# A change to a kernel

A Trainium2 kernel in raw Bass for eight cores. Each change is traced through the code before it is run; then its result is given, and at the end why.

## The inputs

From the reference program:

~~~python
kernel_name = 'mk_seq_preln_d1_jaxref_1024_17a599'
~~~

The reference program's inputs, by name, type and shape, before any split over the cores:

~~~text
L0_attn_x: float32 [8, 2048, 1024]
L0_attn_W_in: float32 [4096, 1024]
L0_attn_A_log: float32 [2048, 16]
L0_attn_W_B: float32 [16, 2048]
L0_attn_W_C: float32 [16, 2048]
L0_attn_W_dt: float32 [2048, 2048]
L0_attn_b_dt: float32 [2048]
L0_attn_D: float32 [2048]
L0_attn_output_gate: float32 [1]
L0_attn_W_out: float32 [1024, 2048]
L0_ffn_w_gate: float32 [4096, 1024]
L0_ffn_w_up: float32 [4096, 1024]
L0_ffn_w_down: float32 [1024, 4096]
~~~

## The kernel

This version passes the check below. Parts that the changes do not touch are left out, as marked.

~~~python
import contextlib
import numpy as np
import concourse.bass as bass
import concourse.mybir as mybir
from concourse.bass_utils import run_bass_kernel_spmd
F32 = mybir.dt.float32
F16 = mybir.dt.float16
BF16 = mybir.dt.bfloat16
FP8 = mybir.dt.float8e4
ALU = mybir.AluOpType
ACTF = mybir.ActivationFunctionType
AXX = mybir.AxisListType.X
L, D, E, N, II = 2048, 1024, 2048, 16, 4096
CH, NCH = 512, 4
EC, DC = E // 128, D // 128
SL = EC * N
END = NCH * SL
BEGIN, STOP = -80, END + 170
EPS = 1e-5
MAGIC = 12582912.0
MAGIC16 = 1536.0
CAP = 30.0
RA, RH, RC = 6, 6, 6
RF, RI = 5, 3
def spread(start, width, items):
    return [(start + i * width // len(items), it) for i, it in enumerate(items)]
def o_parts(p):
    return [(("o", p, h, d), s) for h in range(2) for d in range(2) for s in range(4)]
def gu_parts(p, halves):
    out = []
    for pairs in halves:
        for ic in range(8):
            for h in pairs:
                for kind in "gu":
                    out += [((kind, p, ic, 2 * h + i), 0) for i in range(2)]
    return out
def d_parts(p, h):
    return [(("d", p, h, d), s) for d in range(2) for s in range(8)]
def xz_parts(ch):
    return ([(("x", ch, c), 0) for c in range(EC)]
            + [(("z", ch, c), 0) for c in range(EC)])
def dt_parts(ch, c):
    return [(("dt", ch, c), s) for s in range(2)]
def stage_parts(ch):
# ... lines 45 to 55 left out
    for c in range(EC):
        ahead = ch * EC + c + 2
        items = dt_parts(ahead // EC, ahead % EC) if ahead < NCH * EC else []
        if ch == 0 and c % 2 == 1:
            items += [(("z", 0, j), 0) for j in (c, c + 1) if j < EC]
        rest = ffn[:nf[c]]
        ffn = ffn[nf[c]:]
        more = xz[:nx[c]]
        xz = xz[nx[c]:]
        if c == 13 and ch + 1 < NCH:
            more = more + [(("bc", ch + 1), s) for s in range(2)]
        if c == 14 and ch + 1 < NCH:
            more = more + [(("bt", ch + 1), 0)]
        out += spread(t0 + c * N, N, items + more + rest)
    return out
def first_parts():
    out = [(-50 + 2 * c, (("x", 0, c), 0)) for c in range(EC)]
    out += [(-18, (("bc", 0), 0)), (-17, (("bc", 0), 1)), (-15, (("bt", 0), 0))]
    for c in range(2):
        out += [(-13 + 2 * c + s, q) for s, q in enumerate(dt_parts(0, c))]
    return out + [(-8, (("z", 0, 0), 0))]
def last_parts():
    p = NCH - 1
    out = [(END + 8 + i + i // 8 * 6, q) for i, q in enumerate(o_parts(p))]
    out += [(END + 36 + i, q) for i, q in enumerate(gu_parts(p, [(0,), (1,)]))]
    out += [(END + 114 + i, q) for i, q in enumerate(d_parts(p, 0))]
    out += [(END + 136 + i, q) for i, q in enumerate(d_parts(p, 1))]
    return out
PARTS = first_parts()
# ... lines 85 to 90 left out
FIRST, FINAL = {}, {}
# ... lines 92 to 94 left out
PARTNER = {}
# ... lines 96 to 98 left out
while _i < len(_zg):
    a, b = _zg[_i], _zg[_i + 1] if _i + 1 < len(_zg) else None
    if b is not None and a[0] == b[0] and _at[b] - _at[a] <= 4:
        PARTNER[b] = a
        _i += 1
    _i += 1
BANKS = 3
BANK, BEFORE = {}, {}
EVICT = {}
SILU = {}
_free = [(-10**6, None)] * BANKS
_timed, _now = [], -10**6
for _t, (_key, _s) in PARTS:
    _t = _now = max(_t, _now)
    if _s == FIRST[_key]:
        _n = 2 if _key[0] in "od" else 1
        _order = sorted(range(BANKS), key=lambda b: _free[b][0])[:_n]
        _t = _now = max(_t, *(_free[b][0] + 1 for b in _order))
        BANK[_key] = _order
        BEFORE[_key] = [_free[b][1] for b in _order]
# ... lines 119 to 131 left out
PARTS = _timed
ORD = {part: i + 1 for i, (_, part) in enumerate(PARTS)}
SLOT = {part: t for t, part in PARTS}
def ends(key):
    return SLOT[key, FINAL[key]]
def part_value(key):
    return ORD[key, FINAL[key]]
AT = {e: {} for e in ("pe", "act", "dve", "pool", "sp")}
def put(engine, t, *what):
    AT[engine].setdefault(t, []).append(what)
for _t, (_key, _s) in PARTS:
    put("pe", _t, _key, _s)
ACT_ORD, DVE_ORD = {}, {}
# ... lines 145 to 150 left out
ZNUM = {k: n for n, k in enumerate(q[0] for _, q in PARTS if q[0][0] == "z")}
for _key in FINAL:
# ... lines 153 to 160 left out
    elif _key[0] == "bt":
        for q in range(4):
            _c0 = (_key[1] - 1) * SL + 15 * N if _key[1] else -12
            put("dve", max(_c0 + 4 * q + 4, _t + 1), "diag", _key[1], q)
            put("sp", max(_c0 + 4 * q + 5, _t + 1), "cload", _key[1], q)
    elif _key[0] == "u":
        put("dve", _t + 1, "peak", _key)
# ... lines 168 to 182 left out
for _p in range(NCH):
    _t1 = EVICT["u", _p, 7, 1][1]
    _t2 = EVICT["u", _p, 7, 3][1]
    for _h, _t in ((0, _t1), (1, max(_t2, _t1 + 4))):
        put("dve", _t + 2, "qscale", _p, _h)
        for i in range(2):
# ... lines 189 to 192 left out
XT = []
# ... lines 194 to 199 left out
for _p in range(NCH):
# ... lines 201 to 204 left out
    for _h in range(2):
        _d1 = EVICT["d", _p, 0, 1][1]
        _t = EVICT["u", _p, 7, 3][1] + 4 if _h == 0 else _d1 + 3
        if _p == 0:
            _t = max(_t, SL + 11 * N + 11)
        XT += [("d", 4 * _p + 2 * _h + i, _t + i, 0) for i in range(2)]
XUSE = {(k, tg): i for i, (k, tg, _, _) in enumerate(XT)}
for _k, _tg, _t, _t2 in XT:
    put("sp", _t, "xload", _k, _tg)
    if _k == "n":
        put("dve", _t2, "stat", "n", _tg)
        put("act", _t2 + 1, "rstd", "n", _tg)
        put("dve", _t2 + 1, "ln1", _tg)
        put("sp", _t2 + 2, "xnstore", _tg)
put("sp", BEGIN + 12, "xnturn", 0)
put("sp", -40, "xnturn", 1)
put("sp", 14 * N + 8, "xnturn", 2)
put("sp", SL + 14 * N + 8, "xnturn", 3)
PREP = []
for _i, (_pass, _m, _j) in enumerate([(a, m, j) for a in ("abs", "tern") for m in range(2)
                                      for j in range(32)]):
    PREP.append((_pass, _m, _j, 2 * _i))
for _i, (_pass, _m, _j) in enumerate([(a, 2, j) for a in ("abs", "tern")
                                      for j in range(32)]):
    PREP.append((_pass, _m, _j, SL + 5 * N + 2 + (_i * 96) // 64 + (6 if _i >= 32 else 0)))
NP0 = 128
for _i, (_pass, _m, _j, _t) in enumerate(PREP):
    put("sp", _t - (4 if _i < NP0 else 2), "pload", _i)
    put("act", _t, _pass, _i)
    if _pass == "abs" and _j == 31:
        put("dve", _t + 1 if _m == 2 else _t, "psum", _m)
    if _pass == "tern":
        put("dve", _t + 1, "tern", _i)
        put("sp", _t + 2, "pstore", _i)
NB = sorted([(t2, "n", tg) for k, tg, _, t2 in XT if k == "n"]
            + [(t, w[0], 4 * w[1] + w[2]) for t, ws in AT["dve"].items() for w in ws
               if w[0] == "ln2"])
NBUSE = {(k, i): n for n, (_, k, i) in enumerate(NB)}
NB_TERN = sum(t < PREP[NP0 + 32][3] for t, _, _ in NB)
assert all(t < PREP[NP0 + 32][3] or t > PREP[-1][3] + 2 for t, _, _ in NB)
LN = {w[1:]: n for n, w in enumerate(
    w for t in sorted(AT["dve"]) for w in AT["dve"][t] if w[0] == "stat")}
for _p in range(NCH):
    for _g in range(4):
        _t = (_p + 1) * SL + (6 if _g == 3 else _g + (3 if _p == 0 else -6))
        put("sp", _t, "yload", _p, _g)
for _k in range(NCH * EC):
    put("dve", _k * N + N + 3, "yev", _k)
    put("pool", _k * N + N + 3, "gate", _k)
    put("sp", _k * N + N + 4, "ystore", _k)
    put("sp", _k * N + N - 2, "zload", _k)
CASTS = ([("x", i) for i in range(4)] + [("dt", 0), ("z", 0), ("dt", 1), ("dt", 2),
         ("z", 1), ("dt", 3), ("dt", 4), ("z", 2), ("dt", 5), ("z", 3), ("dt", 6),
         ("dt", 7), ("o", 0), ("o", 1)])
CAST = {c: i for i, c in enumerate(CASTS)}
for _i in range(len(CASTS)):
    put("pool", BEGIN + _i if _i < 8 else 4 + 6 * (_i - 8), "cast", _i)
def tile_of(key, s):
    kind = key[0]
    if kind == "dt":
        return "F", ("wdt", key[1], key[2])
    if kind == "o":
        return "F", ("wo", key[1], key[2], key[3], s)
    if kind in "gu":
        h = key[3] // 2 if key[1] == NCH - 1 else 0
        return "F", ("w" + kind, key[1], h, key[2])
    if kind == "d":
        return "F", ("wd", key[1], key[2], key[3], s // 2)
    if kind in "xz":
        return "I", ("w" + kind, key[1], key[2])
    return None, None
RING = {"F": [], "I": []}
WIDX, NEED, DONE = {}, {}, {}
for _t, (_key, _s) in PARTS:
    _r, _w = tile_of(_key, _s)
    if _r:
        if _w not in WIDX:
            WIDX[_w] = len(RING[_r])
            RING[_r].append(_w)
            NEED[_w] = _t
        DONE[_w] = (_t, ORD[_key, _s])
for _r, _size, _lead in (("F", RF, 24), ("I", RI, 20)):
    for _i, _w in enumerate(RING[_r]):
        _t = max(NEED[_w] - _lead, BEGIN + 14)
        if _w[0:2] == ("wd", 0):
            _t = max(_t, PREP[-1][3] + 3)
        if _i >= _size:
            _t = max(_t, DONE[RING[_r][_i - _size]][0] + 1)
        assert _t < NEED[_w], (_w, _t, NEED[_w])
        put("sp", _t, "wload", _r, _i)
for _eng, _table in (("act", ACT_ORD), ("dve", DVE_ORD)):
    _n = 0
    for _t in sorted(AT[_eng]):
        for _w in AT[_eng][_t]:
            if _w[0] == "evict":
                _n += 2 if _w[1][0] in "od" else 1
                _table[_w[1]] = _n
def exp_value(tau):
    t = tau // 2 * 2 - 4
    return tau + 1 + min(max(t // 2, 0), (END - SL) // 2)
def u_value(j):
    return j + 1 + max(0, j - 2)
def y_value(q):
    return q + 1 + min(q + 3, END // 2)
def build_program():
    nc = bass.Bass("TRN2", target_bir_lowering=False)
    def given(name, shape):
        return nc.dram_tensor(name, shape, F32, kind="ExternalInput").ap()
    x_in = given("x", [L, D])
    w_in = given("w_in", [32 * 128, 1024])
    w_dt = given("w_dt", [16 * 128, 2048])
    w_out = given("w_out", [8 * 128, 2048])
    w_ffn = [given("w_g", [1024, 4096]), given("w_u", [1024, 4096]),
             given("w_d", [1024, 4096])]
    w_bc = given("w_bc", [128, EC * 32])
    a_log = given("a_log", [128, SL])
    b_dt = given("b_dt", [128, EC])
    d_vec = given("d_vec", [128, EC])
    gate = given("gate", [1])
    out = nc.dram_tensor("out", [L, D], F32, kind="ExternalOutput").ap()
    def kept(name, shape, dtype):
        return nc.dram_tensor(name, shape, dtype).ap()
    win_s = kept("win_s", [32 * 128, 1024], BF16)
    wdt_s = kept("wdt_s", [16 * 128, 2048], BF16)
    wout_s = kept("wout_s", [8 * 128, 2048], BF16)
    wq_s = [kept(f"wq{i}_s", [1024, 4096], FP8) for i in range(3)]
    xn_s = kept("xn_s", [NCH, DC, CH, 128], BF16)
    iq_s = kept("iq_s", [2 * NCH, DC, 256, 128], BF16)
    q2_s = kept("q2_s", [2 * NCH, 32, 256, 128], BF16)
    w_s = kept("w_s", [NCH * EC, 4, 128, 128], BF16)
    sz_s = kept("sz_s", [NCH * EC, 128, CH], BF16)
    yb_s = kept("yb_s", [NCH, EC, 128, CH], BF16)
    bc_s = kept("bc_s", [NCH, 32, CH], BF16)
    x1_s = kept("x1_s", [L, D], F32)
    base = contextlib.ExitStack()
    def keep(name, shape, dtype, **k):
        return base.enter_context(nc.sbuf_tensor(name, shape, dtype, **k))
    def region(rows):
        with contextlib.ExitStack() as es:
            return [es.enter_context(nc.sbuf_tensor(n, s, d, is_transpose_dest=t))
                    for n, s, d, t in rows]
    xnF = keep("xnF", [128, DC * CH], BF16, is_transpose_dest=True)
    xqF = keep("xqF", [128, DC * CH], BF16, is_transpose_dest=True)
    wT = [keep(f"wT{i}", [128, CH], BF16, is_transpose_dest=True) for i in range(3)]
    xs = keep("xs", [128, 2 * EC * CH], BF16)
    dtb = keep("dtb", [128, 3 * CH], BF16)
    wv = keep("wv", [128, CH], BF16)
    szb = keep("szb", [128, 2 * CH], BF16)
    szev = keep("szev", [128, 2 * CH], BF16)
    a_t = keep("a_t", [128, RA * CH], F32)
    H_t = keep("H_t", [128, RH * CH], F32)
    hc = keep("hc", [128, RC * CH], BF16)
    diag = keep("diag", [128, 4 * N * 128], BF16)
    Cb = keep("Cb", [128, N * CH], BF16)
    ysum = keep("ysum", [128, CH], F32)
    yb = keep("yb", [128, 2 * CH], BF16)
    xt = keep("xt", [128, 2 * D], F32)
    xc = keep("xc", [128, D], F32)
    nb = keep("nb", [128, 2 * D], BF16)
    wF = keep("wF", [128, RF * 2048], BF16)
    wI = keep("wI", [128, RI * 1024], BF16)
    spt = keep("spt", [128, CH], F32)
    A_all = keep("A_all", [128, SL], F32)
    h_state = keep("h_state", [128, SL], F32)
    wbc = keep("wbc", [128, EC * 32], BF16)
    BCsb = keep("BCsb", [32, CH], BF16)
    BT = keep("BT", [128, 4 * N], BF16)
    ident = keep("ident", [128, 128], BF16)
    ones = keep("ones", [128, 128], F32)
    D_all = keep("D_all", [128, EC], F32)
    bdt = keep("bdt", [128, EC], F32)
    bcap = keep("bcap", [128, EC], F32)
    cst = keep("cst", [128, 4], F32)
    cols = keep("cols", [128, 8], F32)
    gcol = keep("gcol", [128, 2], F32)
    acc = keep("acc", [128, 96], F32)
    asum = keep("asum", [128, 1], F32)
    st = keep("st", [128, 16], F32)
    lnc = keep("lnc", [128, 4], F32)
    sgam = keep("sgam", [128, 16], F32)
    suam = keep("suam", [128, 16], F32)
    beta = keep("beta", [128, 16], F32)
    qsc = keep("qsc", [128, 16], F32)
    pk = keep("pk", [128, 32], F32)
    pkm = keep("pkm", [128, 4], F32)
    (gu,) = region([("gu", [128, 4 * II], BF16, False)])
    (q2F,) = region([("q2F", [128, 4 * II], BF16, True)])
    (ybr,) = region([("ybr", [128, EC * CH], BF16, False)])
    pf0, p16a, p8a = region([("pf0", [128, 4 * 1024], F32, False),
                             ("p16a", [128, 2 * 1024], BF16, False),
                             ("p8a", [128, 4 * 1024], FP8, False)])
    u_ps = base.enter_context(nc.psum_tensor("u_ps", [128, 2048], F32))
    y_ps = base.enter_context(nc.psum_tensor("y_ps", [128, CH], F32))
    ps = [base.enter_context(nc.psum_tensor(f"ps{i}", [128, CH], F32))
          for i in range(BANKS)]
    sem = nc.alloc_semaphore
    def sems(name, n):
        return [sem(f"{name}{i}") for i in range(n)]
    s_con, s_aexp, s_ident, s_ready = (sem(n) for n in ("con", "aexp", "ident", "ready"))
    s_cast = sems("cast", len(CASTS))
    s_wbc = sem("wbc_in")
    s_scan, s_exp, s_hc, s_uy = (sem(n) for n in ("scan", "exp", "hc", "uy"))
    s_part, s_actev, s_dveev = sem("part"), sem("actev"), sem("dveev")
    s_soft, s_w, s_wst, s_wt = sem("soft"), sem("wmul"), sem("wst"), sems("wt", 3)
# ... lines 409 to 423 left out
    def blk(t, i, w=CH):
        return t[:, i * w:(i + 1) * w]
    def u_tile(tau):
        pair = u_ps[:, tau // 2 % 2 * 1024:tau // 2 % 2 * 1024 + 1024]
        return pair.rearrange("p (t n) -> p t n", n=2)[:, :, tau % 2]
    def slots(engine):
        for t in range(BEGIN, STOP):
            yield t, AT[engine].get(t, [])
    def pbuf(i):
        return blk(pf0, i % 4, 1024) if i < NP0 else blk(xt, (i - NP0) % 2, D)
    def p16buf(i):
        if i < NP0:
            return blk(p16a, i % 2, 1024)
        return blk(nb, i % 2, D)
    def p8buf(i):
        if i < NP0:
            return blk(p8a, i % 4, 1024)
        return xc[:, :].bitcast(FP8)[:, i % 4 * 1024:i % 4 * 1024 + 1024]
    def sync_program(sp):
# ... lines 443 to 447 left out
        def x_free(i):
            if i < 2:
                return
            kind, tg = XT[i - 2][0:2]
            if kind == "n":
                sp.wait_ge(s_ln1, tg + 1)
            elif kind == "o":
                sp.wait_ge(s_x1st[i % 2], 16 * (tg // 2 + 1))
                sp.wait_ge(s_ln2, tg + 1)
            else:
                sp.wait_ge(s_outst[i % 2], 16 * (tg // 2 + 1))
        def x_load(kind, tg):
            i = XUSE[kind, tg]
            x_free(i)
            rows = slice(tg * 128, tg * 128 + 128)
            if kind == "d":
                sp.wait_ge(s_x1st[i % 2], 16 * (tg // 2 + 1))
                if tg < 4:
                    sp.wait_ge(s_pact, len(PREP))
                    sp.wait_ge(s_pdve, 96)
            src = x1_s if kind == "d" else x_in
            sp.dma_start(out=blk(xt, i % 2, D), in_=src[rows, :]
                         ).then_inc(s_xl[i % 2], 16)
        def xn_store(tg):
            n = NBUSE["n", tg]
            sp.wait_ge(s_ln1, tg + 1)
            sp.dma_start(out=xn_s[tg // 4, :, tg % 4 * 128:tg % 4 * 128 + 128, :]
                         .rearrange("d t j -> t d j"),
                         in_=blk(nb, n % 2, D).rearrange("t (d j) -> t d j", j=128)
                         ).then_inc(s_nbst[n % 2], 16)
        def xn_turn(ch):
            for tg in (4 * ch + 2, 4 * ch + 3):
                n = NBUSE["n", tg]
                sp.wait_ge(s_nbst[n % 2], 16 * (n // 2 + 1))
            if ch > 1:
                sp.wait_ge(s_part, part_value(("z", ch - 1, EC - 1)))
            dst = xqF if ch == 0 else xnF
            sp.dma_start(out=dst[:, :], in_=xn_s[ch].rearrange("d t j -> (d t) j"),
                         transpose=True).then_inc(s_xnF, 16)
# ... lines 487 to 524 left out
        def w_store(key):
            k = key[1] * EC + key[2]
            sp.wait_ge(s_w, k + 1)
            sp.dma_start(out=w_s[k].rearrange("b d t -> d b t"),
                         in_=wv[:, :].rearrange("d (b t) -> d b t", b=4)
                         ).then_inc(s_wst, 16)
        def w_turn(key):
            k = key[1] * EC + key[2]
            sp.wait_ge(s_wst, 16 * (k + 1))
            if k >= 3:
                sp.wait_ge(s_uy, u_value((k - 3) * 8 + 7))
            sp.dma_start(out=wT[k % 3][:, :], in_=w_s[k].rearrange("b d t -> (b d) t"),
                         transpose=True).then_inc(s_wt[k % 3], 16)
        def z_store(key):
            k, n = key[1] * EC + key[2], ZNUM[key]
            sp.wait_ge(s_actev, ACT_ORD[key])
            sp.dma_start(out=sz_s[k], in_=blk(szev, n % 2)).then_inc(s_szst[n % 2], 16)
        def z_load(k):
            n = ZNUM["z", k // EC, k % EC]
            sp.wait_ge(s_szst[n % 2], 16 * (n // 2 + 1))
            if k >= 2:
                sp.wait_ge(s_yb, k - 1)
            sp.dma_start(out=blk(szb, k % 2), in_=sz_s[k]).then_inc(s_szl[k % 2], 16)
        def bc_store(ch):
            sp.wait_ge(s_actev, ACT_ORD["bc", ch])
            sp.dma_start(out=bc_s[ch], in_=BCsb[:, :]).then_inc(s_bcst, 16)
        def c_load(ch, q):
            sp.wait_ge(s_bcst, 16 * (ch + 1))
            if ch > 0:
                sp.wait_ge(s_hc, ch * SL - N + 4 * q + 4)
            sp.dma_start(out=Cb[:, 4 * q * CH:(4 * q + 4) * CH]
                         .rearrange("p (n t) -> p n t", n=4),
                         in_=bc_s[ch, N + 4 * q:N + 4 * q + 4, :].partition_broadcast(128)
                         ).then_inc(s_cb[q], 16)
        def y_store(k):
            sp.wait_ge(s_yb, k + 1)
            sp.dma_start(out=yb_s[k // EC, k % EC], in_=blk(yb, k % 2)
                         ).then_inc(s_ybst[k % 2], 16)
# ... lines 563 to 576 left out
        def x1_store(p, b):
            tg = 4 * p + b
            i = XUSE["o", tg]
            sp.wait_ge(s_dveev, DVE_ORD["o", p, b // 2, 1])
            sp.dma_start(out=x1_s[tg * 128:tg * 128 + 128, :], in_=blk(xt, i % 2, D)
                         ).then_inc(s_x1st[i % 2], 16)
        def iq_store(p, b):
            tg = 4 * p + b
            n = NBUSE["ln2", tg]
            sp.wait_ge(s_ln2, tg + 1)
            sp.dma_start(out=iq_s[tg // 2, :, b % 2 * 128:b % 2 * 128 + 128, :]
                         .rearrange("d t j -> t d j"),
                         in_=blk(nb, n % 2, D).rearrange("t (d j) -> t d j", j=128)
                         ).then_inc(s_nbst[n % 2], 16)
        def iq_turn(p, h):
            for b in (2 * h, 2 * h + 1):
                n = NBUSE["ln2", 4 * p + b]
                sp.wait_ge(s_nbst[n % 2], 16 * (n // 2 + 1))
            if h == 0:
                if p > 0:
                    sp.wait_ge(s_part, part_value(("u", p - 1, 7, 3)))
                else:
                    sp.wait_ge(s_part, part_value(("z", 0, EC - 1)))
            sp.dma_start(out=blk(xqF, h, 2048),
                         in_=iq_s[2 * p + h].rearrange("d t j -> (d t) j"),
                         transpose=True).then_inc(s_xqF, 16)
        def q2_store(p, b):
            sp.wait_ge(s_q2, 4 * p + b + 1)
            sp.dma_start(out=q2_s[2 * p + b // 2, :, b % 2 * 128:b % 2 * 128 + 128, :]
                         .rearrange("k t j -> t k j"),
                         in_=blk(gu, b, II).rearrange("t (k j) -> t k j", j=128)
                         ).then_inc(s_q2st[b // 2], 16)
        def q2_turn(p, h, half):
            sp.wait_ge(s_q2st[h], 32 * (p + 1))
            at = h * 8192 + half * 4096
            sp.dma_start(out=q2F[:, at:at + 4096],
                         in_=q2_s[2 * p + h, 16 * half:16 * half + 16]
                         .rearrange("k t j -> (k t) j"),
                         transpose=True).then_inc(s_q2F[h], 16)
        def out_store(p, b):
            tg = 4 * p + b
            i = XUSE["d", tg]
            sp.wait_ge(s_dveev, DVE_ORD["d", p, b // 2, 1])
            sp.dma_start(out=out[tg * 128:tg * 128 + 128, :], in_=blk(xt, i % 2, D)
                         ).then_inc(s_outst[i % 2], 16)
        def p_load(i):
            m, j = PREP[i][1:3]
            if i < NP0:
                if i >= 4:
                    sp.wait_ge(s_pact, i - 3)
                    if PREP[i - 4][0] == "tern":
                        sp.wait_ge(s_p16, i - 4 - 64 + 1)
                s = s_pl0[i % 4]
            else:
                n = i - NP0
                if n == 0:
                    sp.wait_ge(s_ln2, 4)
                    for s in s_x1st:
                        sp.wait_ge(s, 32)
                if n >= 2:
                    sp.wait_ge(s_pact, i - 1)
                    if PREP[i - 2][0] == "tern":
                        sp.wait_ge(s_p16, i - 2 - 96 + 1)
                s = s_pl1[n % 2]
            rows = slice(j // 4 * 128, j // 4 * 128 + 128)
            sp.dma_start(out=pbuf(i),
                         in_=w_ffn[m][rows, j % 4 * 1024:j % 4 * 1024 + 1024]
                         ).then_inc(s, 16)
        def p_store(i):
            m, j = PREP[i][1:3]
            v = i - 64 if i < NP0 else i - 96
            sp.wait_ge(s_pdve, v + 1)
            rows = slice(j // 4 * 128, j // 4 * 128 + 128)
            s = s_pst0 if i < NP0 else s_pst1
            sp.dma_start(out=wq_s[m][rows, j % 4 * 1024:j % 4 * 1024 + 1024],
                         in_=p8buf(i)).then_inc(s[i % 4], 16)
        for t, work in slots("sp"):
            for w in work:
                if w[0] == "wload":
                    w_load(*w[1:])
                elif w[0] == "xload":
                    x_load(*w[1:])
                elif w[0] == "xnstore":
                    xn_store(w[1])
                elif w[0] == "xnturn":
                    xn_turn(w[1])
                elif w[0] == "wstore":
                    w_store(w[1])
                elif w[0] == "wturn":
                    w_turn(w[1])
                elif w[0] == "zstore":
                    z_store(w[1])
                elif w[0] == "zload":
                    z_load(w[1])
                elif w[0] == "bcstore":
                    bc_store(w[1][1])
                elif w[0] == "cload":
                    c_load(*w[1:])
                elif w[0] == "ystore":
                    y_store(w[1])
                elif w[0] == "yload":
                    y_load(*w[1:])
                elif w[0] == "x1store":
                    x1_store(*w[1:])
                elif w[0] == "iqstore":
                    iq_store(*w[1:])
                elif w[0] == "iqturn":
                    iq_turn(*w[1:])
                elif w[0] == "q2store":
                    q2_store(*w[1:])
                elif w[0] == "q2turn":
                    q2_turn(*w[1:])
                elif w[0] == "outstore":
                    out_store(*w[1:])
                elif w[0] == "pload":
                    p_load(w[1])
                else:
                    p_store(w[1])
        for s in s_outst:
            sp.wait_ge(s, 16 * 8)
    def gpsimd_program(gp):
        gp.memset(ident[:, :], 1.0)
        gp.drain()
        gp.affine_select(ident[:, :], ident[:, :], [[-1, 128]], ALU.is_equal, 0.0,
                         base=0, channel_multiplier=1).then_inc(s_ident, 1)
        gp.dma_start(out=wbc[:, :], in_=w_bc[:, :]).then_inc(s_wbc, 16)
        def cast(i):
            kind, j = CASTS[i]
            if i >= 3:
                gp.wait_ge(s_cast[i - 3], 16)
            if kind in "xz":
                r = slice((j + (4 if kind == "z" else 0)) * 512,
                          (j + (4 if kind == "z" else 0)) * 512 + 512)
                dst, src = win_s, w_in
            elif kind == "dt":
                r, dst, src = slice(j * 256, j * 256 + 256), wdt_s, w_dt
            else:
                r, dst, src = slice(j * 512, j * 512 + 512), wout_s, w_out
            gp.dma_start(out=dst[r, :], in_=src[r, :]).then_inc(s_cast[i], 16)
        for t, work in slots("pool"):
            for w in work:
                if w[0] == "cast":
                    cast(w[1])
            if 0 <= t < END:
                if t % SL < N and t % 4 == 0:
                    gp.wait_ge(s_cb[t % SL // 4], 16 * (t // SL + 1))
                gp.wait_ge(s_scan, t + 1)
                gp.tensor_tensor(blk(hc, t % RC), blk(H_t, t % RH), blk(Cb, t % N),
                                 ALU.mult).then_inc(s_hc, 1)
            for w in work:
                if w[0] == "gate":
                    k = w[1]
                    gp.wait_ge(s_yev, k + 1)
                    gp.wait_ge(s_szl[k % 2], 16 * (k // 2 + 1))
                    if k >= 2:
                        gp.wait_ge(s_ybst[k % 2], 16 * (k // 2))
                    gp.tensor_tensor(blk(yb, k % 2), ysum[:, :], blk(szb, k % 2),
                                     ALU.mult).then_inc(s_yb, 1)
    def scalar_program(sc):
        sc.preload_act_table_set("natural_log_exp_and_others")
        sc.wait_ge(s_con, 64)
        sc.activation(A_all[:, :], A_all[:, :], ACTF.Exp).then_inc(s_aexp, 1)
        sc.activation(gcol[:, 0:1], gcol[:, 0:1], ACTF.Exp, scale=-1.0
                      ).then_inc(s_aexp, 1)
        sc.wait_ge(s_ready, 2)
        def carry(tau):
            sc.wait_ge(s_scan, tau + 2)
            if tau + 1 < END - SL:
                at = tau % SL
                r = tau % RH
                src = H_t[:, r * CH:(r + 2) * CH].rearrange("p (n t) -> p n t", n=2)
                sc.copy(h_state[:, at:at + 2], src[:, :, CH - 1]).then_inc(s_exp, 1)
        def decay(tau):
            k = tau // N
            if tau % N == 0:
                sc.wait_ge(s_dveev, DVE_ORD["dt", k // EC, k % EC])
            sc.activation(blk(a_t, tau % RA), blk(dtb, k % 3), ACTF.Exp,
                          scale=A_all[:, tau % SL:tau % SL + 1]).then_inc(s_exp, 1)
        def soft(step, key):
            k = key[1] * EC + key[2]
            c = key[2]
            if step == "relu":
                sc.wait_ge(s_part, part_value(key))
                if k > 0:
                    sc.wait_ge(s_w, k)
                sc.activation(spt[:, :], ps[BANK[key][0]][:, :], ACTF.Relu,
                              bias=bcap[:, c:c + 1], scale=-1.0).then_inc(s_soft, 1)
            elif step == "dexp":
                sc.wait_ge(s_soft, 3 * k + 1)
                sc.activation(spt[:, :], spt[:, :], ACTF.Exp, bias=cst[:, 0:1],
                              scale=-1.0).then_inc(s_soft, 1)
            else:
                sc.wait_ge(s_soft, 3 * k + 2)
                sc.activation(spt[:, :], spt[:, :], ACTF.Ln, bias=cst[:, 1:2]
                              ).then_inc(s_soft, 1)
        def evict(key):
            src = ps[BANK[key][0]]
            sc.wait_ge(s_part, part_value(key))
            if key[0] == "x":
                ch, c = key[1:]
                if ch >= 2 and c == 0:
                    sc.wait_ge(s_yev, (ch - 1) * EC - 1)
                if ch >= 2 and c == EC - 1:
                    sc.wait_ge(s_yev, (ch - 1) * EC)
                sc.copy(blk(xs, ch % 2 * EC + c), src[:, :]).then_inc(s_actev, 1)
            elif key[0] == "bc":
                if key[1] > 0:
                    sc.wait_ge(s_bcst, 16 * key[1])
                    sc.wait_ge(s_part, part_value(("bt", key[1] - 1)))
                sc.copy(BCsb[:, :], src[0:32, :]).then_inc(s_actev, 1)
            elif key[0] == "z":
                n = ZNUM[key]
                if n >= 2:
                    sc.wait_ge(s_szst[n % 2], 16 * (n // 2))
                sc.activation(blk(szev, n % 2), src[:, :], ACTF.Silu
                              ).then_inc(s_actev, 1)
            else:
                _, p, ic, b = key
                if ic == 0:
                    sc.wait_ge(s_ln2, 4 * p + b + 1)
                sc.activation(blk(gu, b * 8 + ic), src[:, :], ACTF.Silu,
                              scale=sgam[:, 4 * p + b:4 * p + b + 1]
                              ).then_inc(s_actev, 1)
        def rstd(kind, tg):
            n = LN[kind, tg]
            sc.wait_ge(s_var, n + 1)
            sc.activation(lnc[:, 1:2], lnc[:, 1:2], ACTF.Ln, bias=cst[:, 3:4]
                          ).then_inc(s_rstd, 1)
            sc.wait_ge(s_rstd, 2 * n + 1)
            sc.activation(lnc[:, 1:2], lnc[:, 1:2], ACTF.Exp, scale=-0.5
                          ).then_inc(s_rstd, 1)
        def tile_in(i):
            if i < NP0:
                sc.wait_ge(s_pl0[i % 4], 16 * (i // 4 + 1))
            else:
                sc.wait_ge(s_pl1[(i - NP0) % 2], 16 * ((i - NP0) // 2 + 1))
        def mean_pass(i):
            m, j = PREP[i][1:3]
            tile_in(i)
            sc.activation(pbuf(i), pbuf(i), ACTF.Abs,
                          accum_out=acc[:, m * 32 + j:m * 32 + j + 1]
                          ).then_inc(s_pact, 1)
        def value_pass(i):
            m = PREP[i][1]
            tile_in(i)
            sc.wait_ge(s_mcol, m + 1)
            sc.activation(pbuf(i), pbuf(i), ACTF.Identity, bias=cst[:, 2:3],
                          scale=cols[:, 2 * m + 1:2 * m + 2]).then_inc(s_pact, 1)
        for t, work in slots("act"):
            if t % 2 == 0:
                if 2 <= t <= END:
                    carry(t - 2)
                if 0 <= t + 4 < END:
                    decay(t + 4)
                    decay(t + 5)
            silu = [w for w in work if w[0] == "evict" and w[1][0] in "zg"]
            for w in work:
                if w[0] in ("relu", "dexp", "dln"):
# ... lines 835 to 849 left out
    def vector_program(ve):
# ... lines 851 to 865 left out
        def moments(kind, tg):
            i = XUSE[kind, tg]
            tile = blk(xt, i % 2, D)
            if kind == "n":
                ve.wait_ge(s_xl[i % 2], 16 * (i // 2 + 1))
            else:
                ve.wait_ge(s_dveev, DVE_ORD["o", tg // 4, tg % 4 // 2, 1])
            ve.bn_stats(st[:, 0:6], tile[:, 0:512])
            ve.bn_stats(st[:, 6:12], tile[:, 512:1024])
            ve.drain()
            ve.bn_aggr(lnc[:, 0:2], st[:, 0:12])
            ve.drain().then_inc(s_var, 1)
        def nb_free(n):
            if n >= 2:
                ve.wait_ge(s_nbst[n % 2], 16 * (n // 2))
        def ln1(tg):
            i, n = XUSE["n", tg], NBUSE["n", tg]
            tile = blk(xt, i % 2, D)
            nb_free(n)
            ve.wait_ge(s_rstd, 2 * LN["n", tg] + 2)
            ve.tensor_scalar(blk(nb, n % 2, D), tile, lnc[:, 0:1], lnc[:, 1:2],
                             ALU.subtract, ALU.mult).then_inc(s_ln1, 1)
        def ln2(p, b):
# ... lines 889 to 895 left out
            ve.drain()
            ve.tensor_reduce(lnc[:, 2:3], xc[:, :], AXX, ALU.max,
                             apply_absolute_value=True)
            ve.drain()
# ... lines 900 to 915 left out
        def evict(key):
            kind = key[0]
            src = ps[BANK[key][0]]
            if kind == "dt":
# ... lines 920 to 923 left out
                ve.scalar_tensor_tensor(blk(dtb, k % 3), src[:, :], bdt[:, c:c + 1],
                                        spt[:, :], ALU.add, ALU.max
                                        ).then_inc(s_dveev, 1)
                if k > 0:
# ... lines 928 to 938 left out
            elif kind == "ms":
                m = key[1]
                ve.tensor_scalar(cols[:, 2 * m:2 * m + 1], src[:, 0:1],
                                 1.0 / (D * II), 1e-5, ALU.mult, ALU.max
                                 ).then_inc(s_dveev, 1)
                ve.drain()
                ve.reciprocal(cols[:, 2 * m + 1:2 * m + 2], cols[:, 2 * m:2 * m + 1])
                ve.drain().then_inc(s_mcol, 1)
            elif kind == "u":
                _, p, ic, b = key
                tg = 4 * p + b
                s = blk(gu, b * 8 + ic)
                ve.wait_ge(s_actev, ACT_ORD["g", p, ic, b])
                ve.scalar_tensor_tensor(s, src[:, :], suam[:, tg:tg + 1], s,
                                        ALU.mult, ALU.mult).then_inc(s_dveev, 1)
            else:
                _, p, h, d = key
                for j in range(2):
                    tg = 4 * p + 2 * h + j
                    i = XUSE[kind, tg]
                    tile = xt[:, i % 2 * D + d * 512:i % 2 * D + d * 512 + 512]
                    col = gcol[:, 1:2] if kind == "o" else beta[:, tg:tg + 1]
                    if d == 0:
                        ve.wait_ge(s_xl[i % 2], 16 * (len(
                            [q for q in range(i + 1) if q % 2 == i % 2])))
                    ve.scalar_tensor_tensor(tile, ps[BANK[key][j]][:, :], col, tile,
                                            ALU.mult, ALU.add).then_inc(s_dveev, 1)
        def peak(key):
            _, p, ic, b = key
            ve.wait_ge(s_dveev, DVE_ORD[key])
            ve.tensor_reduce(pk[:, b * 8 + ic:b * 8 + ic + 1], blk(gu, b * 8 + ic), AXX,
                             ALU.max, apply_absolute_value=True).then_inc(s_peak, 1)
        def q_scale(p, h):
            g = slice(4 * p + 2 * h, 4 * p + 2 * h + 2)
            m = pkm[:, 0:2]
            ve.drain()
            ve.tensor_reduce(m, pk[:, h * 16:h * 16 + 16]
                             .rearrange("t (b o) -> t b o", b=2), AXX, ALU.max)
            ve.drain()
            ve.tensor_scalar_max(m, m, 1e-5)
            ve.drain()
            ve.tensor_scalar(beta[:, g], m, 1.0 / 127.0, cols[:, 4:5],
                             ALU.mult, ALU.mult)
            ve.reciprocal(qsc[:, g], m)
            ve.drain()
            ve.tensor_scalar_mul(qsc[:, g], qsc[:, g], 127.0)
            ve.drain().then_inc(s_qs, 1)
        def quantise(p, b):
            tg = 4 * p + b
            v = blk(gu, b, II)
            v16 = v.bitcast(F16)
            ve.tensor_scalar(v16, v, qsc[:, tg:tg + 1], MAGIC16, ALU.mult, ALU.add)
            ve.drain()
            ve.tensor_scalar_add(v, v16, -MAGIC16).then_inc(s_q2, 1)
        def diagonal(ch, q):
            ve.wait_ge(s_dveev, DVE_ORD["bt", ch])
            if ch == 0:
                ve.wait_ge(s_ident, 1)
            else:
                ve.wait_ge(s_uy, u_value((ch * SL - N + 4 * q + 2) // 2))
            for i in range(2):
                dst = diag[:, :].rearrange("t (b q j n) -> t b q j n", b=4, q=8, n=2)[
                    :, :, 2 * q + i, :, :]
                col = BT[:, :].rearrange("t (b q n) -> t b q n", b=4, n=2)[
                    :, :, 2 * q + i, :]
                for b in range(4):
                    o = ve.tensor_tensor(
                        dst[:, b, :, :], ident[:, :].unsqueeze(2).to_broadcast([128, 128, 2]),
                        col[:, b, :].unsqueeze(1).to_broadcast([128, 128, 2]), ALU.mult)
            ve.drain().then_inc(s_diag, 1)
        def mean_sum(m):
            ve.wait_ge(s_pact, 32 * (m + 1) if m < 2 else NP0 + 32)
            if m > 0:
                ve.wait_ge(s_mcol, m)
            ve.reduce_sum(asum[:, :], acc[:, 32 * m:32 * m + 32], AXX
                          ).then_inc(s_asum, 1)
        def ternary(i):
            v = i - 64 if i < NP0 else i - 96
            ve.wait_ge(s_pact, i + 1)
            if i >= NP0:
                for j, s in enumerate(s_nbst):
                    ve.wait_ge(s, 16 * ((NB_TERN + 1 - j) // 2))
                if v >= 68:
                    ve.wait_ge(s_pst1[i % 4], 16 * ((v - 64) // 4))
            elif v >= 4:
                ve.wait_ge(s_pst0[i % 4], 16 * (v // 4))
            ve.drain()
            ve.tensor_scalar(p16buf(i), pbuf(i), MAGIC, 1.0, ALU.subtract, ALU.min
                             ).then_inc(s_p16, 1)
            ve.drain()
            ve.tensor_scalar(p8buf(i), p16buf(i), -1.0, None, ALU.max, saturate=False
                             ).then_inc(s_pdve, 1)
        def y_evict(k):
            ve.wait_ge(s_uy, y_value(8 * k + 7))
            if k > 0:
                ve.wait_ge(s_yb, k)
            ve.scalar_tensor_tensor(ysum[:, :], blk(xs, k // EC % 2 * EC + k % EC),
                                    D_all[:, k % EC:k % EC + 1], y_ps[:, :],
                                    ALU.mult, ALU.add).then_inc(s_yev, 1)
        def scan(tau):
            if tau % 2 == 0:
                ve.wait_ge(s_uy, u_value(tau // 2))
                ve.wait_ge(s_exp, exp_value(tau + 1))
            at = tau % SL
            ve.tensor_tensor_scan(blk(H_t, tau % RH), blk(a_t, tau % RA), u_tile(tau),
                                  h_state[:, at:at + 1], ALU.mult, ALU.add
                                  ).then_inc(s_scan, 1)
        for t, work in slots("dve"):
            for w in work:
                if w[0] == "stat":
                    moments(*w[1:])
                elif w[0] == "ln1":
                    ln1(w[1])
                elif w[0] == "ln2":
                    ln2(*w[1:])
                elif w[0] == "evict":
                    evict(w[1])
                elif w[0] == "peak":
                    peak(w[1])
                elif w[0] == "qscale":
                    q_scale(*w[1:])
                elif w[0] == "q2":
                    quantise(*w[1:])
                elif w[0] == "diag":
                    diagonal(*w[1:])
                elif w[0] == "psum":
                    mean_sum(w[1])
                elif w[0] == "tern":
                    ternary(w[1])
                else:
                    y_evict(w[1])
            if 0 <= t < END:
                scan(t)
    def tensor_program(te):
        te.wait_ge(s_ident, 1)
        te.wait_ge(s_ready, 2)
        def bank_free(key):
            for before in BEFORE[key]:
                if before is not None:
                    if EVICT[before][0] == "act":
                        te.wait_ge(s_actev, ACT_ORD[before])
                    else:
                        te.wait_ge(s_dveev, DVE_ORD[before])
        def weights(key, s):
            ring, w = tile_of(key, s)
            i = WIDX[w]
            if ring == "F":
                te.wait_ge(s_wf[i % RF], 16 * (i // RF + 1))
                return blk(wF, i % RF, 2048)
            te.wait_ge(s_wi[i % RI], 16 * (i // RI + 1))
            return blk(wI, i % RI, 1024)
        def part(key, s):
            kind = key[0]
            if s == 0:
                bank_free(key)
            b0 = ps[BANK[key][0]]
            if kind == "dt":
                _, ch, c = key
                wt = weights(key, s)
                if c == 0 and s == 0:
                    te.wait_ge(s_actev, ACT_ORD["x", ch, EC - 1])
                for k in range(8 * s, 8 * s + 8):
                    m = te.matmul(b0[:, :], blk(wt, k, 128), blk(xs, ch % 2 * EC + k),
                                  start=(k == 0), stop=(k == EC - 1))
            elif kind in "xz":
                _, ch, c = key
                wt = weights(key, s)
                if kind == "x" and c == 0:
                    te.wait_ge(s_xnF, 16 * (ch + 1))
                src = xqF if ch == 0 else xnF
                for k in range(DC):
                    m = te.matmul(b0[:, :], blk(wt, k, 128), blk(src, k),
                                  start=(k == 0), stop=(k == DC - 1))
            elif kind == "bc":
                ch = key[1]
                if s == 0:
                    te.wait_ge(s_wbc, 16)
                    te.wait_ge(s_actev, ACT_ORD["x", ch, EC - 1])
                for k in range(8 * s, 8 * s + 8):
                    m = te.matmul(b0[0:32, :], blk(wbc, k, 32),
                                  blk(xs, ch % 2 * EC + k),
                                  start=(k == 0), stop=(k == EC - 1))
            elif kind == "bt":
                te.wait_ge(s_actev, ACT_ORD["bc", key[1]])
                for b in range(4):
                    m = te.matmul(b0[:, b * 32:b * 32 + 32], blk(BCsb, b, 128),
                                  ident[0:32, 0:32], start=True, stop=True)
            elif kind == "ms":
                te.wait_ge(s_asum, key[1] + 1)
                m = te.matmul(b0[:, 0:1], ones[:, :], asum[:, :], start=True, stop=True)
            elif kind in "gu":
                _, p, ic, b = key
                wt = weights(key, s).bitcast(FP8)
                if kind == "g" and ic == 0 and b % 2 == 0:
                    te.wait_ge(s_xqF, 16 * (2 * p + b // 2 + 1))
                for k in range(DC):
                    at = b // 2 * 2048 + k * 256 + b % 2 * 128
                    m = te.matmul(b0[:, :], xqF[:, at:at + 128], blk(wt, k),
                                  start=(k == 0), stop=(k == DC - 1))
            elif kind == "o":
                _, p, h, d = key
                wt = weights(key, s)
                if h == 0 and d == 0 and s == 0:
                    te.wait_ge(s_ybr, 64 * (p + 1))
                for k in range(4):
                    for j in range(2):
                        at = (4 * s + k) * CH + (2 * h + j) * 128
                        m = te.matmul(ps[BANK[key][j]][:, :], ybr[:, at:at + 128],
                                      blk(wt, k), start=(s == 0 and k == 0),
                                      stop=(s == 3 and k == 3))
            else:
                _, p, h, d = key
                wt = weights(key, s).bitcast(FP8)
                if d == 0 and s == 0:
                    te.wait_ge(s_q2F[h], 32 * (p + 1))
                for k in range(4):
                    for j in range(2):
                        at = h * 8192 + (4 * s + k) * 256 + j * 128
                        m = te.matmul(ps[BANK[key][j]][:, :], q2F[:, at:at + 128],
                                      blk(wt, s % 2 * 4 + k),
                                      start=(s == 0 and k == 0),
                                      stop=(s == 7 and k == 3))
            m.then_inc(s_part, 1)
        def y_pair(q):
            te.wait_ge(s_hc, 2 * q + 2)
            if q % 8 == 0 and q > 0:
                te.wait_ge(s_yev, q // 8)
            for tau in (2 * q, 2 * q + 1):
                m = te.matmul(y_ps[:, :], ident[:, :], blk(hc, tau % RC),
                              start=(tau % N == 0), stop=(tau % N == N - 1))
            m.then_inc(s_uy, 1)
        def u_pair(j):
            k = j // 8
            if j % 8 == 0:
                te.wait_ge(s_wt[k % 3], 16 * (k // 3 + 1))
            if k % EC == 0 and j % 2 == 0:
                te.wait_ge(s_diag, 4 * (k // EC) + j % 8 // 2 + 1)
            if j >= 2:
                te.wait_ge(s_scan, 2 * j - 2)
            for b in range(4):
                at = j % 2 * 1024 + b * 256
                dg = (b * 8 + j % 8) * 256
                m = te.matmul(u_ps[:, at:at + 256], blk(wT[k % 3], b, 128),
                              diag[:, dg:dg + 256], start=True, stop=True)
            m.then_inc(s_uy, 1)
        for t, work in slots("pe"):
            if t % 2 == 0:
                if 0 <= t - 4 < END:
                    y_pair((t - 4) // 2)
                if 0 <= t + 2 < END:
                    u_pair((t + 2) // 2)
            for key, s in work:
                part(key, s)
    with nc.Block() as block:
        block.sync(sync_program)
        block.gpsimd(gpsimd_program)
        block.scalar(scalar_program)
        block.vector(vector_program)
        block.tensor(tensor_program)
    return nc
def tiles(w, rows, cols):
    r, k = w.shape
    t = w.reshape(r // rows, rows, k // cols, cols // 128, 128)
    return np.ascontiguousarray(t.transpose(0, 2, 4, 3, 1)).reshape(-1, cols // 128 * rows)
def kernel(L0_attn_x, L0_attn_W_in, L0_attn_A_log, L0_attn_W_B, L0_attn_W_C,
           L0_attn_W_dt, L0_attn_b_dt, L0_attn_D, L0_attn_output_gate,
           L0_attn_W_out, L0_ffn_w_gate, L0_ffn_w_up, L0_ffn_w_down):
    def f(a):
        return np.asarray(a, dtype=np.float32)
    xs = np.ascontiguousarray(f(L0_attn_x))
    by_tile = lambda v: np.ascontiguousarray(
        f(v).reshape(EC, 128, -1).transpose(1, 0, 2).reshape(128, -1))
    bc = np.concatenate([f(L0_attn_W_B), f(L0_attn_W_C)], axis=0)
    weights = {
        "w_in": tiles(f(L0_attn_W_in), 128, 1024),
        "w_dt": tiles(f(L0_attn_W_dt), 128, 2048),
        "w_out": tiles(f(L0_attn_W_out), 512, 512),
        "w_g": tiles(f(L0_ffn_w_gate), 512, 1024),
        "w_u": tiles(f(L0_ffn_w_up), 512, 1024),
        "w_d": tiles(f(L0_ffn_w_down), 512, 1024),
        "w_bc": tiles(bc, 32, 2048),
        "a_log": by_tile(L0_attn_A_log),
        "b_dt": by_tile(L0_attn_b_dt),
        "d_vec": by_tile(L0_attn_D),
        "gate": np.ascontiguousarray(f(L0_attn_output_gate)),
    }
    nc = build_program()
    in_maps = []
    for b in range(8):
        m = {"x": np.ascontiguousarray(xs[b])}
        m.update(weights)
        in_maps.append(m)
    res = run_bass_kernel_spmd(nc, in_maps, core_ids=list(range(8)))
    return np.stack([np.asarray(r["out"], dtype=np.float32)
                     for r in res.results], axis=0)
~~~

## The check

Each version is built for the chip and then run in the instruction-level simulator with its race detector on. The run must end, and the outputs must be finite and agree with the reference within bounds. A version can fail by a data race, a semaphore race, a deadlock, NaN or inf, wrong values, a read of memory that it has not written, or a refusal by the build. The simulator fills memory that was never written with NaN and refuses most reads of bytes that still belong to an earlier tile.

## Change 1, to the kernel above

~~~diff
--- before.py
+++ after.py
@@ -303,9 +303,9 @@
     t = tau // 2 * 2 - 4
     return tau + 1 + min(max(t // 2, 0), (END - SL) // 2)
 def u_value(j):
-    return j + 1 + max(0, j - 2)
+    return j + 1 + max(0, j - 3)
 def y_value(q):
-    return q + 1 + min(q + 3, END // 2)
+    return q + 1 + min(q + 4, END // 2)
 def build_program():
     nc = bass.Bass("TRN2", target_bir_lowering=False)
     def given(name, shape):
@@ -721,6 +721,8 @@
                 if t % SL < N and t % 4 == 0:
                     gp.wait_ge(s_cb[t % SL // 4], 16 * (t // SL + 1))
                 gp.wait_ge(s_scan, t + 1)
+                if t >= RC and t % 2 == 0:
+                    gp.wait_ge(s_uy, y_value((t - RC) // 2))
                 gp.tensor_tensor(blk(hc, t % RC), blk(H_t, t % RH), blk(Cb, t % N),
                                  ALU.mult).then_inc(s_hc, 1)
             for w in work:
@@ -1039,6 +1041,8 @@
             if tau % 2 == 0:
                 ve.wait_ge(s_uy, u_value(tau // 2))
                 ve.wait_ge(s_exp, exp_value(tau + 1))
+                if tau >= RH:
+                    ve.wait_ge(s_hc, tau - RH + 2)
             at = tau % SL
             ve.tensor_tensor_scan(blk(H_t, tau % RH), blk(a_t, tau % RA), u_tile(tau),
                                   h_state[:, at:at + 1], ALU.mult, ALU.add
@@ -1183,10 +1187,10 @@
             m.then_inc(s_uy, 1)
         for t, work in slots("pe"):
             if t % 2 == 0:
+                if 0 <= t + 2 < END:
+                    u_pair((t + 2) // 2)
                 if 0 <= t - 4 < END:
                     y_pair((t - 4) // 2)
-                if 0 <= t + 2 < END:
-                    u_pair((t + 2) // 2)
             for key, s in work:
                 part(key, s)
     with nc.Block() as block:
~~~

### Trace

1. Hunks.
 - `u_value` and `y_value` change the counts awaited on `s_uy`.
 - Pool gains a wait on `s_uy` before it writes `hc` slot t%6.
 - Vector gains a wait on `s_hc` before it writes `H_t` slot tau%6.
 - The PE loop issues `u_pair((t + 2) // 2)` before `y_pair((t - 4) // 2)`. This touches `u_ps` (four banks), `y_ps` (one bank) and the order of `s_uy` increments.

2. Are the new counts right? u_pair j sits at slot 2j-2, y_pair q at slot 2q+4. The first issues are u0 (t=-2), u1 (0), u2 (2), u3 and y0 (4), u4 and y1 (6). `u_value(3)` = 4 and matches u0..u3. `u_value(4)` = 5+1 = 6: u0..u3, y0, u4. `y_value(0)` = 1+4 = 5. In general y pairs ahead of u j have 2q+4 < 2j-2, so j-3 of them; u pairs up to y q have j <= q+3, so q+4. Both match.

3. The tail: END = 4*256 = 1024, so 512 u pairs. The last, j=511, is at t=1020, followed by y508. `y_value(508)` = 509+512 = 1021: 512 u and 509 y. `y_value(511)` = 512+512 = 1024, the total. The cap `END // 2` holds.

4. Does `scan` still protect `H_t`? Formerly its `u_value(tau // 2)` included y_pair (tau-6)/2, which had waited for `s_hc` >= tau-4. That pair is now issued after the u pair, so the implied order is gone. The new wait is `s_hc` >= tau-RH+2 = tau-4. At tau=6 it is 2: hc(0) and hc(1) have read slots 0 and 1. The odd scan at 7 overwrites slot 1, covered too. At tau=1022 it is 1018, covering hc(1016) and hc(1017). ACT also reads `H_t` in `carry`; `exp_value(tau+1)` counts (tau-4)/2 carries, through carry(tau-6), unchanged.

5. Does Pool still protect `hc`? At t=6 it waits `y_value(0)` = 5, so y0 has read slots 0 and 1; hc(7) follows on the same engine. At t=1022, q=508 has read hc(1016) and hc(1017). PE matmuls complete in program order, as the Trainium skill's TensorE page states, so the increment on y0's second matmul covers both reads.

6. Who else uses these counts? `diagonal` waits for u pair (ch*256-16+4q+2)/2, the last reader of its diag pair; the new position still includes it. `w_turn` waits u pair 8(k-3)+7, the last reader of `wT[k % 3]`. `y_evict` waits `y_value(8k+7)`, and y_pair 8k+8 still waits `s_yev`, so `y_ps` is never read while written. `u_pair` still waits `s_scan` >= 2j-2, freeing its two-bank half from scans 2j-4 and 2j-3.

7. Could the swap deadlock? y(t) now stands behind u(t), which needs scan(t-1). `y_evict` k is at DVE slot 16k+19 ahead of scan(16k+19) and needs y at PE slot 16k+18. The u pair there needs only scan(16k+17), done before. y_pair 8k+8, at slot 16k+20, follows a u pair needing scan(16k+19), which follows that eviction. No cycle. Another possible block: u at 16k+18 waiting on `s_diag` when k ends a chunk. It needs diag q=1, at DVE slot ch*256-8 unless its bt part is late; bt is scheduled around c=14 by partly omitted code. u at slot 16k+18 does not reach a new `s_wt` wait, which falls at slots 14 mod 16.

8. New waits in the loop: scan(t) needs hc(t-5); hc(t-5) needs scan(t-5) and at most y at slot t-8 or so; y at slot t-8 needs hc(t-11). Gate k sits after hc(16k+19) and needs `y_evict` k, whose y pair needs hc(16k+15), earlier on Pool. All edges point back. The two added waits restate edges formerly implied, so they add no new blocking.

9. `s_uy` is incremented only by PE and `s_hc` only by Pool, in order; no wait can be met by another increment. Values and operands are unchanged. Parts of `evict`, `ln2`, `scalar_program`, `stage_parts`, `w_load` and `y_load` are omitted; nothing printed ties them to the y/u order.

10. Weighing: no fault was found. The riskiest access is the scan's write of `H_t` while Pool reads it, closed by `ve.wait_ge(s_hc, tau - RH + 2)`; its twin on `hc` is closed by `y_value((t - RC) // 2)`. The version is expected to pass.

Verdict before the run: it passes the check (chance of passing: 93 in 100).

### Result

The version passed the check. It also gave the right result on a Trainium2 chip.

## Why change 1 passed

A near version failed with a data race:

~~~text
RaceCondition: Single-core race (core 0)
WRITE(hc) without proper synchronization with prior op READ(hc) which is PE instruction #213, but this WRITE is only synchronized with PE instructions through #212.
Prior Instruction I-14825 :  PE Matmult out=[dt.float32@y_ps_set:[[512, 128], [1, 512]]] in=[dt.bfloat16@hc_set:[[3072, 128], [1, 512]], dt.bfloat16@ident_set:[[128, 128], [1, 128]]] start_tensor_calc=True stop_tensor_calc=False tile_size=(128, 128) tile_position=(0, 0) 
[cut]
~~~

From that version to this one:

~~~diff
--- before.py
+++ after.py
@@ -722,4 +722,6 @@
                     gp.wait_ge(s_cb[t % SL // 4], 16 * (t // SL + 1))
                 gp.wait_ge(s_scan, t + 1)
+                if t >= RC and t % 2 == 0:
+                    gp.wait_ge(s_uy, y_value((t - RC) // 2))
                 gp.tensor_tensor(blk(hc, t % RC), blk(H_t, t % RH), blk(Cb, t % N),
                                  ALU.mult).then_inc(s_hc, 1)
~~~

The easiest place to break was reuse of `hc`. Pool writes `blk(hc, t % RC)` with RC = 6, so hc(6) overwrites the bytes that y pair 0 reads for tau 0. In the kernel before the change, order came indirectly: Pool waits `s_scan`, and scan(6) waited `u_value(3)` = 5, which then counted u0 to u2, y0 and u3. With `u_pair` issued first, `u_value(3)` is 4, namely u0 to u3, so that chain ends one pair short of y0. The added `gp.wait_ge(s_uy, y_value((t - RC) // 2))` asks for 5 at t = 6 and so includes y0.

The near version lacks only that wait, and its message names a write of `hc` against PE #213, a matmul into `y_ps` with start True and stop False, ordered only through #212. That is likely y0's first matmul, directly after u3's last; the message names no tau. `H_t` lost its implied order likewise and is held by `ve.wait_ge(s_hc, tau - RH + 2)`; removing that was not run. The rule comes from code and message: a slot's writer must be ordered after its last reader. The chip run agreed for this version.

The trace in hindsight. The forecast was right. Step 5 decided it, with step 2's counts beneath it: 4 for `u_value(3)` and 5 for `y_value(0)` recount correctly, and the near run failed exactly where that wait is missing. Step 4's 2 and 1018, step 7's slots 16k+18 and 16k+19, and step 8's hc(t-5) and hc(t-11) also recount. Step 7's remark on when the bt part falls rested on left-out lines, and step 9 could not see them either; the pass settles both doubts for the checker.

To carry over. When two issue groups on one engine are swapped and a cumulative wait count is lowered to match, list every buffer whose reuse relied on the count that dropped out. Require for each a wait, direct or through a chain of other engines' waits, that covers the last reader.
